# A change to a kernel

A Trainium2 kernel in raw Bass. Each change is traced through the code before it is run; then its result is given, and at the end why.

## The inputs

From the reference program:

~~~python
kernel_name = 'mk_gnn_preln_d4_gnn_r8_6fb394'
~~~

The reference program's inputs, by name, type and shape:

~~~text
x: float32 [6250, 96]
src: int32 [200000]
dst: int32 [200000]
edge_attr_32: float32 [200000, 32]
L0_gnn_W1_l: float32 [96, 96]
L0_gnn_b1: float32 [96]
L0_gnn_W1_r: float32 [96, 96]
L0_gnn_W2_l: float32 [96, 96]
L0_gnn_b2: float32 [96]
L0_gnn_W2_r: float32 [96, 96]
L1_gnn_W_self: float32 [96, 96]
L1_gnn_W_neigh: float32 [96, 96]
L1_gnn_b: float32 [96]
L2_gnn_W1_msg: float32 [96, 96]
L2_gnn_W1_edge: float32 [32, 96]
L2_gnn_W1_root: float32 [96, 96]
L2_gnn_b1: float32 [96]
L2_gnn_W2_msg: float32 [96, 96]
L2_gnn_W2_edge: float32 [32, 96]
L2_gnn_W2_root: float32 [96, 96]
L2_gnn_b2: float32 [96]
L3_gnn_W1: float32 [96, 96]
L3_gnn_b1: float32 [96]
L3_gnn_W2: float32 [96, 96]
L3_gnn_b2: float32 [96]
L3_gnn_gn1_w: float32 [96]
L3_gnn_gn1_b: float32 [96]
L3_gnn_gn1_a: float32 [96]
L3_gnn_gn2_w: float32 [96]
L3_gnn_gn2_b: float32 [96]
L3_gnn_gn2_a: float32 [96]
~~~

## The kernel

This version passes the check below. Parts that the changes do not touch are left out, as marked.

~~~python
from contextlib import ExitStack
import concourse.bass as bass
from concourse import mybir
P = 128
N, E, D, DE = 6250, 200000, 96, 32
TILES = -(-N // P)
NPAD = TILES * P
GROUP = 7
GROUPS = TILES // GROUP
HALF = 16
STEP = 2 * HALF
STEPS = -(-E // (P * STEP))
SLOTS = STEPS * STEP
TAIL = E - (P - 1) * SLOTS
MAIN, REST = 112, 15
QUAD = P // DE
BIG = 3.4028235e38
PAD_NODE = 8191
SRC_BITS = 13
WIN = 8
WINDOWS = NPAD // WIN
ROW = 32
ROWS = P * SLOTS // ROW
WIN_TILES = 3
# ... lines 25 to 30 stand in the diff
A_BUFS = 4
PARTS = 3
EPS = 1e-5
WEIGHTS = ["L0_gnn_W1_l", "L0_gnn_W1_r", "L0_gnn_W2_l", "L0_gnn_W2_r", "L1_gnn_W_self",
           "L1_gnn_W_neigh", "L2_gnn_W1_msg", "L2_gnn_W1_root", "L2_gnn_W2_msg",
           "L2_gnn_W2_root", "L3_gnn_W1", "L3_gnn_W2"]
BIASES = {"L0_gnn_W1_l": "L0_gnn_b1", "L0_gnn_W2_l": "L0_gnn_b2", "L1_gnn_W_self": "L1_gnn_b",
          "L2_gnn_W1_root": "L2_gnn_b1", "L2_gnn_W2_root": "L2_gnn_b2",
          "L3_gnn_W1": "L3_gnn_b1", "L3_gnn_W2": "L3_gnn_b2"}
NORMS = ["L3_gnn_gn1_w", "L3_gnn_gn1_b", "L3_gnn_gn1_a", "L3_gnn_gn2_w", "L3_gnn_gn2_b",
         "L3_gnn_gn2_a"]
STAGES = [
# ... lines 43 to 64 left out
    ("graphnorm", 1, "h2", "x"),
]
def numbered():
    seen = {}
    for i, s in enumerate(STAGES):
# ... lines 70 to 76 stand in the diff
    def __call__(self, ins):
# ... lines 78 to 87 stand in the diff
    return how, sum(s[2] == how for s in PASSES[:k])
def build(nc, a, out):
    f32, bf16, i32, f8 = mybir.dt.float32, mybir.dt.bfloat16, mybir.dt.int32, mybir.dt.float8e4
    ALU = mybir.AluOpType
    ACT = mybir.ActivationFunctionType
    AX = mybir.AxisListType
    with ExitStack() as ctx:
        def sb(name, shape, dt=f32):
            return ctx.enter_context(nc.sbuf_tensor(name, shape, dt))
        def sem(name):
            return ctx.enter_context(nc.semaphore(name))
# ... lines 99 to 105 stand in the diff
        h = sb("h_sb", [P, TILES, D])
        h2 = sb("h2_sb", [P, TILES, D])
        agg = sb("agg_sb", [P, TILES, D])
        tmp = sb("tmp_sb", [P, TILES, D])
        node_tile = {"x": x, "h": h, "h2": h2, "agg": agg, "agg2": tmp}
        src = sb("src_sb", [P, SLOTS + STEP], i32)
        dst_f = sb("dst_f", [P, SLOTS])
        keep = sb("keep", [P, SLOTS])
        idx_stage = sb("idx_stage", [P, 2, HALF], i32)
        keep_stage = sb("keep_stage", [P, 2, HALF])
        edge_buf = sb("edge_buf", [P, 2 * HALF * (2 * D + DE)])
# ... lines 117 to 122 left out
        eaT = sb("eaT", [P, 2, HALF // QUAD, P])
        fix_row = sb("fix_row", [P, D])
        fixed = sb("fixed", [P, D])
# ... lines 126 to 152 stand in the diff
            for v in shape[1:]:
                n *= v
            size = {f32: 4, i32: 4, bf16: 2, f8: 1}[dt]
            assert at * 4 + n * size <= TILES * D * 4 and n * size % 4 == 0
            v = tile[:, :, :].rearrange("p t f -> p (t f)")[0:shape[0], at:at + n * size // 4]
            v = v if dt == f32 else v.bitcast(dt)
            names = "abcd"[:len(shape) - 1]
            if len(names) == 1:
# ... lines 161 to 183 stand in the diff
        stat = sb("stat", [P, 2, TILES])
        prev_i = sb("prev_i", [P, 1], i32)
        col = sb("col", [P, 8])
        first_i = sb("first_i", [P, 1], i32)
        start_i = sb("start_i", [P, 1], i32)
        wide = sb("wide", [P, D])
        crossT = sb("crossT", [D, P])
# ... lines 191 to 199 left out
        ps = ctx.enter_context(nc.psum_tensor("ps", [P, 8, 512], f32))
        ps_nodeT = [ps[0:D, 2 * i:2 * i + 2, :].rearrange("p b (t n) -> p (b t) n", n=P)[:, 0:GROUP, :]
                    for i in range(2)]
        ps_out = ps[:, 4:6, :].rearrange("p b (t n) -> p (b t) n", n=P)[:, 0:GROUP, 0:D]
# ... lines 204 to 233 stand in the diff
        projected = sem("projected")
        drained = sem("drained")
# ... lines 236 to 257 left out
        eaT_ready = [sem(f"eaT_ready{i}") for i in range(2)]
        edge_ready = [sem(f"edge_ready{i}") for i in range(2)]
# ... lines 260 to 265 stand in the diff
        rows_ready = sem("rows_ready")
        win_gathered = [sem(f"win_gathered{i}") for i in range(2)]
        decoded_ready = sem("decoded_ready")
        dec_turned = sem("dec_turned")
        colsT_ready = sem("colsT_ready")
        build_hot = sem("build_hot")
        cells_ready = sem("cells_ready")
        cells_copied = sem("cells_copied")
        block_stored = sem("block_stored")
        stage_free = sem("stage_free")
# ... lines 276 to 281 left out
        a_used = [sem(f"a_used{i}") for i in range(A_BUFS)]
        acc_used = sem("acc_used")
        out_stored = sem("out_stored")
        marks = sem("marks")
        EDGE_PARTS = [(0, MAIN), (MAIN, P - 1), (P - 1, P)]
        def by_tile(v):
# ... lines 288 to 294 stand in the diff
        LAST_N = N - LAST * P
        block = ctx.enter_context(nc.Block())
        @block.sync
        def _(sp):
            def load_edges(to, v, done):
                for p0, p1 in EDGE_PARTS:
                    part = v[p0 * SLOTS:min(p1 * SLOTS, E)]
                    w = part.shape[0] // (p1 - p0)
                    sp.dma_start(to[p0:p1, 0:w], part.rearrange("(p s) -> p s", s=w)).then_inc(done, 16)
            def store_running(r, hf, q, n):
                sp.wait_ge(q["scanned"][hf], r + STEPS * n + 2)
                sp.dma_start(running_rows[:, bass.ds(r * (STEP * D) + hf * HALF * D, HALF * D)],
                             run[:, hf, :, :].rearrange("p s f -> p (s f)")).then_inc(q["stored"][hf], 16)
            def load_attributes(r, hf):
                at = bass.ds(r * (STEP * DE) + hf * HALF * DE, HALF * DE)
                for p0, p1 in EDGE_PARTS:
                    v = a["edge_attr_32"][p0 * SLOTS:p1 * SLOTS, :] if p1 < P else edge_tail
                    sp.dma_start(ea[p0:p1, hf, :, :].rearrange("p s f -> p (s f)"),
                                 v.rearrange("(p s) f -> p (s f)", s=SLOTS)[:, at]).then_inc(ea_loaded[hf], 16)
            sp.sem_inc(stage_free, 1)
            sp.wait_ge(zeroed, 1)
            for i, q in enumerate(sets.values()):
                for hf in range(2):
                    sp.dma_start(running_rows[:, (2 * i + hf) * HALF * D:(2 * i + hf + 1) * HALF * D],
                                 run[:, hf, :, :].rearrange("p s f -> p (s f)")).then_inc(q["stored"][hf], 16)
            load_edges(dst_i, a["dst"], dst_loaded)
# ... lines 321 to 329 stand in the diff
                         ).then_inc(loaded, 16)
            for i, name in enumerate(WEIGHTS):
                sp.dma_start(w_all[0:D, i, :], a[name]).then_inc(loaded, 16)
                if name in BIASES:
                    sp.dma_start(w_all[D:D + 1, i, :], a[BIASES[name]].unsqueeze(0)).then_inc(loaded, 16)
            for i, name in enumerate(("L2_gnn_W1_edge", "L2_gnn_W2_edge")):
                for q in range(QUAD):
# ... lines 337 to 359 stand in the diff
                if stage[0] != "edges":
                    continue
                how, n = place(k)
                q = sets[how]
                if how == "sum":
                    with sp.If(dense):
                        with sp.Fori(0, GROUPS) as r:
                            for b in range(GROUP):
                                uses = len(range(b % A_BUFS, GROUP, A_BUFS))
                                sp.wait_ge(a_used[b % A_BUFS], r * uses + uses * GROUPS * n + b // A_BUFS + 1)
# ... lines 370 to 378 left out
                else:
# ... lines 380 to 383 left out
                    with sp.Fori(0, STEPS - 1) as r:
                        for hf in range(2):
                            store_running(r, hf, q, n)
                            sp.wait_ge(ea_turned[hf], r + STEPS * n + 1)
                            load_attributes(r + 1, hf)
                    for hf in range(2):
                        store_running(STEPS - 1, hf, q, n)
            sp.wait_ge(stage_done, len(STAGES))
            sp.dma_start(by_tile(out[0:LAST * P, :]), x[:, 0:LAST, :]).then_inc(out_stored, 16)
            sp.dma_start(out[LAST * P:N, :], x[0:LAST_N, LAST, :]).then_inc(out_stored, 16)
# ... lines 394 to 422 stand in the diff
                        pool.wait_ge(q["table_stored"], 16 * (n + 1))
                        pool.wait_ge(q["idx_ready"][hf], r + (STEPS + 1) * n + 1)
                        pool.wait_ge(q["scanned"][hf], r + STEPS * n + 1)
                        pool.sem_inc(marks, 1)
                        for s in range(HALF):
                            gather(msg[:, hf, s, :], table, idx_stage[:, hf, s:s + 1], q["gathered"][n][hf])
                for hf in range(2):
                    pool.wait_ge(q["stored"][hf], 16 * STEPS * (n + 1) + 16)
# ... lines 431 to 448 left out
        @block.scalar
        def _(act):
# ... lines 451 to 470 stand in the diff
                if stage[0] in ("norm", "graphnorm"):
                    roots += 1
# ... lines 473 to 475 left out
                elif stage[0] == "project":
                    n = len(stage[1])
                    with act.Fori(0, GROUPS) as r:
                        act.wait_ge(transposed, r + GROUPS * k + 1)
                        for j, (name, _) in enumerate(stage[1]):
                            last = act.copy(node_stage[:, j, :, :],
                                            node_tile[name][:, bass.ds(r * GROUP, GROUP), :])
                        last.then_inc(staged, 1)
                        act.wait_ge(transposed, r + GROUPS * k + 2)
                        act.wait_ge(projected, r + GROUPS * k + 1)
                        for j in range(n):
                            last = act.copy(nodeT[0:D, j, :, :], ps_nodeT[j])
                        last.then_inc(lhs_ready, 1)
                elif stage[0] == "edges" and stage[2] == "max":
                    m = place(k)[1]
                    with act.Fori(0, STEPS) as r:
                        for hf in range(2):
                            act.wait_ge(ea_turned[hf], r + STEPS * m + 1)
                            act.wait_ge(edge_ready[hf], r + STEPS * m + 1)
# ... lines 495 to 539 stand in the diff
            dense = pe.value_load(ok_i[0:1, 0:1], min_val=0, max_val=1)
            def dense_pass(n):
                pe.wait_ge(parts_ready, n + 1)
                with pe.Fori(0, GROUPS) as r:
                    for b in range(GROUP):
# ... lines 545 to 548 left out
                        pe.sem_inc(marks, 1)
                        for t in range(TILES):
                            last = pe.matmul(ps[:, b, 0:PARTS * D], a_buf[:, buf, t, :],
# ... lines 552 to 560 left out
            for i, k, stage in numbered():
# ... lines 562 to 583 left out
                elif stage[0] == "edges":
# ... lines 585 to 590 left out
                    else:
                        with pe.Fori(0, STEPS) as r:
                            for hf in range(2):
# ... lines 594 to 602 left out
                                for g in range(HALF // QUAD):
                                    last = pe.matmul(ps_edge[:, g, :], eaT[:, hf, g, :],
# ... lines 605 to 609 left out
        def _(dve):
# ... lines 611 to 613 left out
            for s in (drained, edge_used, *sets["sum"]["scanned"], *sets["max"]["scanned"]):
                dve.sem_inc(s, 1)
            dve.sem_inc(acc_used, GROUP)
            dve.sem_inc(build_hot, 1)
            def end_stage(ins, i):
                ins.then_inc(stage_done, 1)
                dve.wait_ge(stage_done, i + 1)
            def over_tiles(v):
# ... lines 622 to 630 stand in the diff
            dve.wait_ge(ready, 1)
# ... lines 632 to 645 stand in the diff
            chain(dve.tensor_copy(prev_f, prev_i[:, :]))
            chain(dve.tensor_tensor(join, dst_f[:, 0:1], prev_f, ALU.is_equal))
            chain(dve.tensor_tensor(full, dst_f[:, 0:1], dst_f[:, SLOTS - 1:SLOTS], ALU.is_equal))
            chain(dve.tensor_tensor(cross, join, full, ALU.mult))
            chain(dve.tensor_scalar(scratch, dst_f[:, :], dst_f[:, 0:1], None, ALU.is_equal, ALU.add,
                                    accum_out=first_n))
            chain(dve.tensor_tensor(first_f, start_f, first_n, ALU.add))
# ... lines 653 to 701 stand in the diff
                key = win_keys[:, par, :]
                chain(dve.tensor_scalar(d, key, SRC_BITS, None, ALU.logical_shift_right))
                chain(dve.tensor_scalar(t, key, 7, 63, ALU.logical_shift_right, ALU.bitwise_and))
                if g >= 2:
                    dve.wait_ge(dec_turned, g - 1)
                chain(dve.scalar_tensor_tensor(out=decoded[:, par, 0, :], in0=d, scalar=float(TILES), in1=t,
# ... lines 708 to 735 stand in the diff
            dve.tensor_scalar(ok_i[:, :], ps_bad, 0.0, None, ALU.is_equal).then_inc(ok_ready, 1)
            dve.wait_ge(ok_ready, 1)
# ... lines 738 to 910 left out
~~~

## The check

Each version is built for the chip and then run in the instruction-level simulator with its race detector on. The run must end, and the outputs must be finite and agree with the reference within bounds. A version can fail by a data race, a semaphore race, a deadlock, NaN or inf, wrong values, a read of memory that it has not written, or a refusal by the build. The simulator fills memory that was never written with NaN and refuses most reads of bytes that still belong to an earlier tile.

## Change 1, to the kernel above

~~~diff
--- before.py
+++ after.py
@@ -25,6 +25,7 @@
 WIN_ROWS = WIN_TILES * P // ROW
 WIN_GROUP = 112
 WIN_GROUPS = WINDOWS // WIN_GROUP
+WIN_BLOCKS = TILES // WIN_GROUPS
 QUARTER = 4
 CELLS = WIN * TILES
 MAX_COUNT = 16.0
@@ -70,7 +71,7 @@
         yield i, seen.get(s[0], 0), s
         seen[s[0]] = seen.get(s[0], 0) + 1
 PASSES = [s for s in STAGES if s[0] == "edges"]
-LOADS = 3 + 4 + len(WEIGHTS) + len(BIASES) + 2 * QUAD + len(NORMS)
+LOADS = 2 + len(WEIGHTS) + len(BIASES) + 2 * QUAD + len(NORMS)
 class Chain:
     def __init__(self, engine, sem):
         self.engine, self.sem, self.n, self.reg, self.per = engine, sem, 0, None, 0
@@ -78,10 +79,11 @@
         self.n += 1
         ins.then_inc(self.sem, 1)
         self.engine.wait_ge(self.sem, self.n if self.reg is None else self.reg * self.per + self.n)
-    def enter(self, reg, per):
-        self.reg, self.per, self.at = reg, per, self.n
+    def enter(self, reg, per, first=0):
+        self.reg, self.per, self.at, self.first = reg, per, self.n, first
+        self.n -= first * per
     def leave(self, trips):
-        assert self.n == self.at + self.per
+        assert self.n == self.at + self.per - self.first * self.per
         self.n, self.reg = self.at + self.per * trips, None
 def place(k):
     how = PASSES[k][2]
@@ -99,7 +101,8 @@
         table = nc.dram_tensor("table", (NPAD, D), f32, kind="Internal").ap()
         running = nc.dram_tensor("running", (P * SLOTS, D), f32, kind="Internal").ap()
         keys = nc.dram_tensor("keys", (ROWS, ROW), i32, kind="Internal").ap()
-        starts = nc.dram_tensor("starts", (NPAD + WIN,), i32, kind="Internal").ap()
+        sample_rows = nc.dram_tensor("sample_rows", (P, SLOTS // ROW), f32, kind="Internal").ap()
+        starts = nc.dram_tensor("starts", (NPAD + 1,), f32, kind="Internal").ap()
         adjacency = nc.dram_tensor("adjacency", (TILES, P, TILES * P // 2), bf16, kind="Internal").ap()
         edge_tail = nc.dram_tensor("edge_tail", (SLOTS, DE), f32, kind="Internal").ap()
         x = sb("x_sb", [P, TILES, D])
@@ -126,27 +129,30 @@
         chainT = sb("chainT", [D, P + 1])
         ident = sb("ident", [P, P])
         ones = sb("ones", [P, P])
-        upto = sb("upto", [P, P])
         iota_i = sb("iota_i", [P, P], i32)
         iota_b = sb("iota_b", [P, P], bf16)
-        zeros_b = sb("zeros_b", [P, P], bf16)
         over = sb("over", [P, 4 * TILES])
         neg_max = sb("neg_max", [P, 1])
         bad = sb("bad", [P, 2])
         ok_i = sb("ok_i", [P, 1], i32)
         edges_i = sb("edges_i", [1, 1], i32)
         win_i = sb("win_i", [WIN_GROUP, WIN_GROUPS], i32)
-        start_w = sb("start_w", [WIN_GROUP, WIN_GROUPS], i32)
-        next_w = sb("next_w", [WIN_GROUP, WIN_GROUPS], i32)
-        row_w = sb("row_w", [WIN_GROUP, WIN_GROUPS], i32)
+        v_w = sb("v_w", [WIN_GROUP, WIN_GROUPS])
+        v_n = sb("v_n", [P, TILES])
+        node_i = sb("node_i", [P, TILES], i32)
+        samples = sb("samples", [P, TILES])
+        firsts = sb("firsts", [P, P])
+        find_w = [sb(f"find_w{i}", [WIN_GROUP, WIN_GROUPS]) for i in range(2)]
+        find_n = [sb(f"find_n{i}", [P, TILES]) for i in range(2)]
+        idx_w = sb("idx_w", [WIN_GROUP, WIN_GROUPS], i32)
+        idx_n = sb("idx_n", [P, TILES], i32)
         need_w = sb("need_w", [WIN_GROUP, WIN_GROUPS])
         base_w = sb("base_w", [WIN_GROUP, WIN_GROUPS])
         ramp = sb("ramp", [WIN_GROUP, WIN_GROUPS, WIN_ROWS], i32)
-        row_f = sb("row_f", [WIN_GROUP, WIN_GROUPS])
         ramp_f = sb("ramp_f", [WIN_GROUP, WIN_GROUPS, WIN_ROWS])
         rows_w = sb("rows_w", [WIN_GROUP, WIN_GROUPS, WIN_ROWS], i32)
         cols = sb("cols", [P, 2, WIN_TILES, P // WIN])
-        start_n = sb("start_n", [P, TILES], i32)
+        start_n = sb("start_n", [P, TILES])
         iota_c = sb("iota_c", [P, CELLS], mybir.dt.int16)
         def inside(tile, at, shape, dt):
             n = 1
@@ -161,23 +167,23 @@
                 return v
             return v.rearrange(f"p ({' '.join(names)}) -> p {' '.join(names)}",
                                **{c: m for c, m in zip(names, shape[1:])})
-        dst_lo = inside(h2, 0, [P, SLOTS], bf16)
-        dst_hi = inside(h2, SLOTS // 2, [P, SLOTS], bf16)
-        key_i = inside(h2, SLOTS, [P, SLOTS], i32)
-        lo_hot = inside(agg, 0, [P, 2, HALF, P], bf16)
-        hi_hot = inside(agg, HALF * P, [P, 2, HALF, TILES], bf16)
-        win_keys = inside(h, 0, [WIN_GROUP, 2, WIN_TILES * P], i32)
-        win_tmp = inside(h, 2 * WIN_TILES * P, [WIN_GROUP, 2, WIN_TILES * P], i32)
-        decoded = inside(agg, 0, [WIN_GROUP, 2, 2, WIN_TILES * P], f32)
+        part_i = inside(agg, 0, [P, SLOTS], i32)
+        key_i = inside(h2, 0, [P, SLOTS], i32)
+        near_w = inside(agg, SLOTS, [WIN_GROUP, WIN_GROUPS, P], f32)
+        samples_w = inside(agg, SLOTS + WIN_GROUPS * P, [WIN_GROUP, WIN_GROUPS, SLOTS // ROW], f32)
+        keys_w = inside(agg, 2 * SLOTS, [WIN_GROUP, WIN_GROUPS, ROW], i32)
+        near_n = inside(tmp, SLOTS, [P, TILES, P], bf16)
+        samples_n = inside(x, 0, [P, TILES, SLOTS // ROW], f32)
+        keys_n = inside(x, TILES * TILES, [P, TILES, ROW], i32)
+        a_stage = inside(h, 0, [P, TILES, P], f8)
+        win_keys = inside(h, SLOTS, [WIN_GROUP, 2, WIN_TILES * P], i32)
+        win_tmp = inside(h, SLOTS + 2 * WIN_TILES * P, [WIN_GROUP, 2, WIN_TILES * P], i32)
+        decoded = inside(h, SLOTS + 4 * WIN_TILES * P, [WIN_GROUP, 2, 2, WIN_TILES * P], f32)
         colsT = inside(h2, 0, [P, 2, WIN_TILES, WINDOWS], f32)
         cell_hot = inside(tmp, 0, [P, 2, QUARTER * WIN_TILES, CELLS], bf16)
         low_hot = inside(agg, 0, [P, 2, QUARTER * WIN_TILES, P], bf16)
-        a_stage = inside(h, 0, [P, TILES, P], f8)
         junk = inside(agg, QUARTER * WIN_TILES * P, [P, 2, QUARTER * CELLS], f32)
         count = sb("count", [P, TILES])
-        total = sb("total", [P, TILES])
-        before = sb("before", [P, TILES])
-        end_f = sb("end_f", [P, TILES])
         end_i = sb("end_i", [P, TILES], i32)
         some = sb("some", [P, TILES])
         mean_scale = sb("mean_scale", [P, TILES])
@@ -204,30 +210,26 @@
         ps_outw = ps[:, 4:6, :].rearrange("p b (t n) -> p (b t) n", n=P)
         ps_eaT = [ps[:, i, :].rearrange("p (q n) -> p q n", n=P) for i in range(2)]
         ps_edge = ps[:, 2:6, 0:QUAD * D]
-        ps_dec = ps[:, 0:4, 0:WIN_TILES * WIN_GROUP].rearrange("p (b v) (k n) -> p b v k n", v=2, n=WIN_GROUP)
+        ps_dec = ps[:, 0:2 * WIN_TILES, CELLS:CELLS + WIN_GROUP].rearrange("p (v k) n -> p v k n", v=2)
         ps_cells = ps[:, :, 0:CELLS].rearrange("p (b w) c -> p b w c", b=2)
-        ps_acc = ps[:, 0:2, 0:PARTS * D]
         ps_bad = ps[:, 7, 0:1]
-        ps_count = ps[:, 6, 0:TILES]
-        ps_cum = ps[:, 6, 64:64 + TILES]
-        ps_tot = ps[:, 6, 128:128 + TILES]
+        ps_firsts = ps[:, 6, 0:P]
         ps_lastT = ps[0:D, 7, 0:P]
         ps_carry = ps[:, 7, 128:128 + D]
         ps_stat = ps[:, 7, 256:256 + D]
         stage_done = sem("stage_done")
         dve_done = sem("dve_done")
         loaded = sem("loaded")
+        src_loaded = sem("src_loaded")
+        x_loaded = sem("x_loaded")
+        nodes_found = sem("nodes_found")
         dst_loaded = sem("dst_loaded")
         zeroed = sem("zeroed")
         ready = sem("constants_ready")
         pool_made = sem("pool_made")
-        hot_ready = sem("hot_ready")
-        hot_used = sem("hot_used")
-        count_ready = sem("count_ready")
-        count_copied = sem("count_copied")
-        cum_ready = sem("cum_ready")
         wide_ready = sem("wide_ready")
         wideT_ready = sem("wideT_ready")
+        crossT_copied = sem("crossT_copied")
         staged = sem("staged")
         transposed = sem("transposed")
         lhs_ready = sem("lhs_ready")
@@ -260,6 +262,10 @@
         edge_used = sem("edge_used")
         keys_made = sem("keys_made")
         keys_stored = sem("keys_stored")
+        firsts_wide = sem("firsts_wide")
+        firsts_turned = sem("firsts_turned")
+        find_ready = sem("find_ready")
+        found = [sem(f"found{i}") for i in range(4)]
         starts_made = sem("starts_made")
         starts_stored = sem("starts_stored")
         starts_loaded = sem("starts_loaded")
@@ -288,7 +294,6 @@
             return v.rearrange("(t p) f -> p t f", p=P)
         running_rows = running.rearrange("(p s) f -> p (s f)", p=P)
         dst_i = tmp[:, :, :].bitcast(i32).rearrange("p t f -> p (t f)")[:, 0:SLOTS]
-        part_i = agg[:, :, :].bitcast(i32).rearrange("p t f -> p (t f)")[:, 0:SLOTS]
         scratch = h[:, :, :].rearrange("p t f -> p (t f)")[:, 0:SLOTS]
         valid, prev_f, join, full, cross, first_n, first_f, start_f = (col[:, i:i + 1] for i in range(8))
         LAST = TILES - 1
@@ -321,9 +326,10 @@
             with nc.allow_non_contiguous_dma(reason="one word for each partition"):
                 sp.dma_start(prev_i[1:P, :], a["dst"][SLOTS - 1:(P - 1) * SLOTS:SLOTS].unsqueeze(1)
                              ).then_inc(dst_loaded, 16)
-            load_edges(src, a["src"], loaded)
-            sp.dma_start(x[:, 0:LAST, :], by_tile(a["x"][0:LAST * P, :])).then_inc(loaded, 16)
-            sp.dma_start(x[0:LAST_N, LAST, :], a["x"][LAST * P:N, :]).then_inc(loaded, 16)
+            load_edges(src, a["src"], src_loaded)
+            sp.wait_ge(keys_made, 1)
+            sp.dma_start(keys.rearrange("(p r) c -> p (r c)", p=P), key_i).then_inc(keys_stored, 16)
+            sp.dma_start(sample_rows, samples[:, :]).then_inc(keys_stored, 16)
             sp.dma_start(edge_tail[0:TAIL, :], a["edge_attr_32"][E - TAIL:E, :]).then_inc(loaded, 16)
             sp.dma_start(edge_tail[TAIL:SLOTS, :].rearrange("(p q) f -> p (q f)", p=64),
                          run[0:64, :, :, :].rearrange("p a s f -> p (a s f)")[:, 0:(SLOTS - TAIL) * DE // 64]
@@ -337,23 +343,23 @@
                     sp.dma_start(w_edge[q * DE:(q + 1) * DE, i, q, :], a[name]).then_inc(loaded, 16)
             for i, name in enumerate(NORMS):
                 sp.dma_start(norm_p[:, i, :], a[name].unsqueeze(0).to_broadcast([P, D])).then_inc(loaded, 16)
-            sp.wait_ge(keys_made, 1)
-            sp.dma_start(keys.rearrange("(p r) c -> p (r c)", p=P), key_i).then_inc(keys_stored, 16)
+            def store_blocks(first, end):
+                with sp.Fori(first, end) as r:
+                    sp.wait_ge(cells_copied, r * 4 + 4 + 2)
+                    sp.sem_inc(marks, 1)
+                    sp.dma_start(adjacency[bass.ds(r, 1), :, :].rearrange("a p n -> (a p) n"),
+                                 a_stage.rearrange("p t n -> p (t n)").bitcast(bf16)).then_inc(block_stored, 16)
+                    sp.wait_ge(block_stored, r * 16 + 16)
+                    sp.sem_inc(stage_free, 1)
+            store_blocks(0, 5 * WIN_BLOCKS)
             sp.wait_ge(starts_made, 1)
             with nc.allow_non_contiguous_dma(reason="single words: one for each node"):
-                sp.dma_start(starts[0:NPAD].rearrange("(t p) -> p t", p=P), start_n[:, :]).then_inc(starts_stored, 16)
-                sp.dma_start(starts[NPAD:NPAD + 1].unsqueeze(0), edges_i[:, :]).then_inc(starts_stored, 16)
+                sp.dma_start(starts[1:NPAD + 1].rearrange("(t p) -> p t", p=P), find_n[1][:, :]
+                             ).then_inc(starts_stored, 16)
+                sp.dma_start(starts[0:1].unsqueeze(0), keep[0:1, 0:1]).then_inc(starts_stored, 16)
                 sp.wait_ge(starts_stored, 32)
-                for to, first in ((start_w, 0), (next_w, WIN)):
-                    sp.dma_start(to[:, :], starts[first:first + NPAD].rearrange("(g w e) -> w g e", w=WIN_GROUP, e=WIN)
-                                 [:, :, 0]).then_inc(starts_loaded, 16)
-            with sp.Fori(0, TILES) as r:
-                sp.wait_ge(cells_copied, r * 4 + 4 + 2)
-                sp.sem_inc(marks, 1)
-                sp.dma_start(adjacency[bass.ds(r, 1), :, :].rearrange("a p n -> (a p) n"),
-                             a_stage.rearrange("p t n -> p (t n)").bitcast(bf16)).then_inc(block_stored, 16)
-                sp.wait_ge(block_stored, r * 16 + 16)
-                sp.sem_inc(stage_free, 1)
+                sp.dma_start(start_n[:, :], starts[0:NPAD].rearrange("(t p) -> p t", p=P)).then_inc(starts_loaded, 16)
+            store_blocks(5 * WIN_BLOCKS, TILES)
             sp.wait_ge(ok_ready, 1)
             dense = sp.value_load(ok_i[0:1, 0:1], min_val=0, max_val=1)
             for i, k, stage in numbered():
@@ -394,29 +400,38 @@
             sp.wait_ge(out_stored, 32)
         @block.gpsimd
         def _(pool):
-            pool.memset(ident[:, :], 0.0)
-            pool.memset(upto[:, :], 1.0).then_inc(pool_made, 1)
+            pool.memset(ident[:, :], 0.0).then_inc(pool_made, 1)
             pool.wait_ge(pool_made, 1)
             pool.affine_select(out=ident[:, :], in_=ident[:, :], compare_op=ALU.not_equal, fill=1.0,
                                base=0, pattern=[[-1, P]], channel_multiplier=1)
-            pool.affine_select(out=upto[:, :], in_=upto[:, :], compare_op=ALU.is_ge, fill=0.0,
-                               base=0, pattern=[[1, P]], channel_multiplier=-1)
             pool.iota(iota_i[:, :], pattern=[[1, P]], base=0, channel_multiplier=0)
             pool.iota(iota_c[:, :], pattern=[[1, CELLS]], base=0, channel_multiplier=0)
             pool.iota(win_i[:, :], pattern=[[WIN_GROUP, WIN_GROUPS]], base=0, channel_multiplier=1)
             pool.iota(ramp[:, :, :], pattern=[[0, WIN_GROUPS], [1, WIN_ROWS]], base=0, channel_multiplier=0)
+            pool.iota(node_i[:, :], pattern=[[P, TILES]], base=1, channel_multiplier=1)
             pool.iota(start_i[:, :], pattern=[[0, 1]], base=0, channel_multiplier=SLOTS).then_inc(ready, 1)
             def gather(to, frm, idx, done):
                 pool.indirect_dma_start(to, None, frm, bass.IndirectOffsetOnAxis(ap=idx, axis=0)
                                         ).then_inc(done, 16)
+            pool.wait_ge(keys_stored, 32)
+            for i, (to, frm, idx) in enumerate(((samples_w, sample_rows, idx_w), (keys_w, keys, idx_w))):
+                pool.wait_ge(find_ready, i + 1)
+                for g in range(WIN_GROUPS):
+                    gather(to[:, g, :], frm, idx[:, g:g + 1], found[i])
             pool.wait_ge(rows_ready, 1)
-            pool.wait_ge(keys_stored, 16)
             for g in range(WIN_GROUPS):
                 if g >= 2:
                     pool.wait_ge(decoded_ready, g - 1)
                 for row in range(WIN_ROWS):
                     gather(win_keys[:, g % 2, row * ROW:(row + 1) * ROW], keys, rows_w[:, g, row:row + 1],
                            win_gathered[g % 2])
+            for i, (to, frm) in enumerate(((samples_n, sample_rows), (keys_n, keys))):
+                pool.wait_ge(find_ready, i + 3)
+                for t in range(TILES):
+                    gather(to[:, t, :], frm, idx_n[:, t:t + 1], found[i + 2])
+            pool.wait_ge(nodes_found, 1)
+            pool.dma_start(x[:, 0:LAST, :], by_tile(a["x"][0:LAST * P, :])).then_inc(x_loaded, 16)
+            pool.dma_start(x[0:LAST_N, LAST, :], a["x"][LAST * P:N, :]).then_inc(x_loaded, 16)
             def edge_pass(q, n):
                 with pool.Fori(0, STEPS) as r:
                     for hf in range(2):
@@ -451,20 +466,23 @@
             for s in (lhs_ready, *eaT_ready):
                 act.sem_inc(s, 1)
             act.sem_inc(cells_copied, 2)
+            def copy_keys(g):
+                act.wait_ge(dec_turned, g + 1)
+                act.copy(colsT[:, :, :, g * WIN_GROUP:(g + 1) * WIN_GROUP], ps_dec).then_inc(colsT_ready, 1)
+            copy_keys(0)
             for g in range(WIN_GROUPS):
-                act.wait_ge(dec_turned, g + 1)
-                act.copy(colsT[:, :, :, g * WIN_GROUP:(g + 1) * WIN_GROUP], ps_dec[:, g % 2, :, :, :]
-                         ).then_inc(colsT_ready, 1)
-            with act.Fori(0, TILES) as r:
-                act.wait_ge(stage_free, r + 1)
-                for c in range(4):
-                    cells = ps_cells[:, c % 2, :, :]
-                    act.wait_ge(cells_ready, r * 4 + c + 3)
-                    act.activation(junk[:, c % 2, :].rearrange("p (w c) -> p w c", c=CELLS), cells, ACT.Relu,
-                                   bias=neg_max[:, :], accum_out=over[:, bass.ds(r * 4 + c, 1)])
-                    act.copy(a_stage[:, :, c * 32:(c + 1) * 32].rearrange("p t (w d) -> p w d t", d=WIN),
-                             cells.rearrange("p w (d t) -> p w d t", t=TILES), saturate=False
-                             ).then_inc(cells_copied, 1)
+                if g + 1 < WIN_GROUPS:
+                    copy_keys(g + 1)
+                with act.Fori(g * WIN_BLOCKS, (g + 1) * WIN_BLOCKS) as r:
+                    act.wait_ge(stage_free, r + 1)
+                    for c in range(4):
+                        cells = ps_cells[:, c % 2, :, :]
+                        act.wait_ge(cells_ready, r * 4 + c + 3)
+                        act.activation(junk[:, c % 2, :].rearrange("p (w c) -> p w c", c=CELLS), cells, ACT.Relu,
+                                       bias=neg_max[:, :], accum_out=over[:, bass.ds(r * 4 + c, 1)])
+                        act.copy(a_stage[:, :, c * 32:(c + 1) * 32].rearrange("p t (w d) -> p w d t", d=WIN),
+                                 cells.rearrange("p w (d t) -> p w d t", t=TILES), saturate=False
+                                 ).then_inc(cells_copied, 1)
             roots = 0
             for i, k, stage in numbered():
                 act.wait_ge(stage_done, i)
@@ -495,45 +513,43 @@
                             act.copy(eaT[:, hf, :, :], ps_eaT[hf]).then_inc(eaT_ready[hf], 1)
         @block.tensor
         def _(pe):
-            for s in (transposed, projected, hot_used, *edge_ready, *a_used):
+            for s in (transposed, projected, *edge_ready, *a_used):
                 pe.sem_inc(s, 1)
             pe.sem_inc(cells_ready, 2)
             pe.wait_ge(ready, 1)
             pe.wait_ge(zeroed, 1)
-            pe.matmul(ps_count, zeros_b[:, :], zeros_b[:, 0:TILES], start=True, stop=False)
-            with pe.Fori(0, STEPS) as r:
-                for hf in range(2):
-                    pe.wait_ge(hot_ready, r * 2 + hf + 1)
-                    for s in range(HALF):
-                        last = pe.matmul(ps_count, lo_hot[:, hf, s, :], hi_hot[:, hf, s, :],
-                                         start=False, stop=False)
-                    last.then_inc(hot_used, 1)
-            pe.matmul(ps_count, zeros_b[:, :], zeros_b[:, 0:TILES], start=False, stop=True).then_inc(count_ready, 1)
-            pe.wait_ge(count_copied, 1)
-            pe.matmul(ps_cum, upto[:, :], count[:, :], start=True, stop=True)
-            pe.matmul(ps_tot, ones[:, :], count[:, :], start=True, stop=True).then_inc(cum_ready, 1)
+            pe.wait_ge(firsts_wide, 1)
+            pe.transpose(ps_firsts, firsts[:, :], ident[:, :]).then_inc(firsts_turned, 1)
             pe.wait_ge(wide_ready, 1)
             pe.transpose(ps_lastT, wide[:, :], ident[:, :]).then_inc(wideT_ready, 1)
-            for g in range(WIN_GROUPS):
+            def turn_keys(g):
                 pe.wait_ge(decoded_ready, g + 1)
-                if g >= 2:
-                    pe.wait_ge(colsT_ready, g - 1)
+                if g:
+                    pe.wait_ge(colsT_ready, g)
+                    if g >= 2:
+                        pe.wait_ge(cells_copied, 4 * WIN_BLOCKS * (g - 1) + 2)
+                else:
+                    pe.wait_ge(crossT_copied, 1)
                 for v in range(2):
                     for j in range(WIN_TILES):
-                        last = pe.transpose(ps_dec[:, g % 2, v, j, :], decoded[:, g % 2, v, j * P:(j + 1) * P],
+                        last = pe.transpose(ps_dec[:, v, j, :], decoded[:, g % 2, v, j * P:(j + 1) * P],
                                             ident[0:WIN_GROUP, 0:WIN_GROUP])
                 last.then_inc(dec_turned, 1)
-            pe.wait_ge(colsT_ready, WIN_GROUPS)
-            with pe.Fori(0, TILES) as r:
-                for c in range(4):
-                    pe.wait_ge(build_hot, r * 4 + c + 2)
-                    pe.wait_ge(cells_copied, r * 4 + c + 1)
-                    for w in range(QUARTER):
-                        for j in range(WIN_TILES):
-                            m = j * QUARTER + w
-                            last = pe.matmul(ps_cells[:, c % 2, w, :], low_hot[:, c % 2, m, :],
-                                             cell_hot[:, c % 2, m, :], start=(j == 0), stop=(j == WIN_TILES - 1))
-                    last.then_inc(cells_ready, 1)
+            turn_keys(0)
+            for g in range(WIN_GROUPS):
+                if g + 1 < WIN_GROUPS:
+                    turn_keys(g + 1)
+                pe.wait_ge(colsT_ready, min(g + 2, WIN_GROUPS))
+                with pe.Fori(g * WIN_BLOCKS, (g + 1) * WIN_BLOCKS) as r:
+                    for c in range(4):
+                        pe.wait_ge(build_hot, r * 4 + c + 2)
+                        pe.wait_ge(cells_copied, r * 4 + c + 1)
+                        for w in range(QUARTER):
+                            for j in range(WIN_TILES):
+                                m = j * QUARTER + w
+                                last = pe.matmul(ps_cells[:, c % 2, w, :], low_hot[:, c % 2, m, :],
+                                                 cell_hot[:, c % 2, m, :], start=(j == 0), stop=(j == WIN_TILES - 1))
+                        last.then_inc(cells_ready, 1)
             pe.wait_ge(bad_ready, 1)
             pe.matmul(ps_bad, ones[:, :], bad[:, 0:1], start=True, stop=True).then_inc(bad_summed, 1)
             pe.wait_ge(ok_ready, 1)
@@ -622,9 +638,9 @@
                 return v.unsqueeze(1).to_broadcast([P, TILES, D])
             def over_features(v):
                 return v.unsqueeze(2).to_broadcast([P, TILES, D])
-            for v, value in ((src, 0), (dst_i, PAD_NODE), (prev_i, -1), (zeros_b, 0.0), (ones, 1.0),
+            for v, value in ((src, 0), (dst_i, PAD_NODE), (prev_i, -1), (ones, 1.0),
                              (w_edge, 0.0), (w_all[D:D + 1, :, :], 0.0), (nodeT[D:D + 1, :, :, :], 1.0),
-                             (chainT[:, 0:1], 0.0), (edge_buf, 0.0), (bad, 0.0), (neg_max, -MAX_COUNT), (edges_i, E), (x[:, LAST, :], 0.0), (keep[:, 0:1], 0.0)):
+                             (chainT[:, 0:1], 0.0), (edge_buf, 0.0), (bad, 0.0), (neg_max, -MAX_COUNT), (keep[:, 0:1], 0.0)):
                 last = dve.memset(v if isinstance(v, bass.AP) else v[tuple(slice(None) for _ in v.shape)], value)
             last.then_inc(zeroed, 1)
             dve.wait_ge(zeroed, 1)
@@ -632,14 +648,47 @@
             chain(dve.tensor_copy(iota_b[:, :], iota_i[:, :]))
             dve.wait_ge(dst_loaded, 64)
             chain(dve.tensor_copy(dst_f[:, :], dst_i))
-            dve.wait_ge(loaded, 16 * LOADS)
+            dve.tensor_copy(firsts[:, :], dst_f[:, 0:1].to_broadcast([P, P])).then_inc(firsts_wide, 1)
+            dve.tensor_copy(samples[:, :], dst_f[:, 0:SLOTS:ROW])
+            dve.wait_ge(src_loaded, 48)
             chain(dve.tensor_scalar(part_i, dst_i, SRC_BITS, None, ALU.logical_shift_left))
             dve.tensor_tensor(key_i, part_i, src[:, 0:SLOTS], ALU.bitwise_or).then_inc(keys_made, 1)
-            dve.wait_ge(keys_made, 1)
-            chain(dve.tensor_scalar(part_i, dst_i, 7, None, ALU.arith_shift_right))
-            chain(dve.tensor_copy(dst_hi[:, :], part_i))
-            chain(dve.tensor_scalar(part_i, dst_i, P - 1, None, ALU.bitwise_and))
-            chain(dve.tensor_copy(dst_lo[:, :], part_i))
+            def below(near, table_row, v, rows):
+                shape = [near.shape[0], near.shape[1], near.shape[2]]
+                chain(dve.tensor_tensor(near, table_row, v.unsqueeze(2).to_broadcast(shape), ALU.is_lt))
+                chain(dve.tensor_reduce(rows, near, AX.X, ALU.add))
+            def find_partition(v, near, find):
+                n, g = v.shape[0], v.shape[1]
+                below(near, firsts[0:n, :].unsqueeze(1).to_broadcast([n, g, P]), v, find[0][:, :])
+                chain(dve.tensor_scalar(find[0][:, :], find[0][:, :], -1.0, 0.0, ALU.add, ALU.max))
+            def find_row(v, rows, find, idx):
+                below(rows, rows, v, find[1][:, :])
+                chain(dve.tensor_scalar(find[1][:, :], find[1][:, :], -1.0, 0.0, ALU.add, ALU.max))
+                chain(dve.scalar_tensor_tensor(out=find[0][:, :], in0=find[0][:, :], scalar=float(SLOTS // ROW),
+                                               in1=find[1][:, :], op0=ALU.mult, op1=ALU.add))
+                dve.tensor_copy(idx[:, :], find[0][:, :]).then_inc(find_ready, 1)
+            def count_below(v, rows_i, near, find):
+                chain(dve.tensor_scalar(rows_i, rows_i, SRC_BITS, None, ALU.logical_shift_right))
+                below(near, rows_i, v, find[1][:, :])
+            chain(dve.tensor_scalar(v_w[:, :], win_i[:, :], float(WIN), None, ALU.mult))
+            chain(dve.tensor_copy(v_n[:, :], node_i[:, :]))
+            dve.wait_ge(firsts_turned, 1)
+            chain(dve.tensor_copy(firsts[:, :], ps_firsts))
+            find_partition(v_w[:, :], near_w, find_w)
+            dve.tensor_copy(idx_w[:, :], find_w[0][:, :]).then_inc(find_ready, 1)
+            find_partition(v_n[:, :], near_n, find_n)
+            dve.wait_ge(found[0], 16 * WIN_GROUPS)
+            find_row(v_w[:, :], samples_w, find_w, idx_w)
+            chain(dve.tensor_copy(ramp_f[:, :, :], ramp[:, :, :]))
+            chain(dve.tensor_scalar(base_w[:, :], win_i[:, :], -float(CELLS), None, ALU.mult))
+            dve.wait_ge(found[1], 16 * WIN_GROUPS)
+            count_below(v_w[:, :], keys_w, near_w[:, :, 0:ROW], find_w)
+            chain(dve.tensor_scalar(find_w[1][:, :], find_w[1][:, :], float(ROW), None, ALU.is_ge))
+            chain(dve.tensor_tensor(find_w[0][:, :], find_w[0][:, :], find_w[1][:, :], ALU.add))
+            dve.tensor_tensor(rows_w[:, :, :], ramp_f[:, :, :],
+                              find_w[0][:, :].unsqueeze(2).to_broadcast([WIN_GROUP, WIN_GROUPS, WIN_ROWS]), ALU.add
+                              ).then_inc(rows_ready, 1)
+            dve.tensor_copy(idx_n[:, :], find_n[0][:, :]).then_inc(find_ready, 1)
             chain(dve.tensor_tensor(keep[:, 1:SLOTS], dst_f[:, 1:SLOTS], dst_f[:, 0:SLOTS - 1], ALU.is_equal))
             chain(dve.tensor_copy(start_f, start_i[:, :]))
             chain(dve.tensor_scalar(valid, start_f, float(LAST_N * SLOTS), None, ALU.is_lt))
@@ -653,49 +702,9 @@
             chain(dve.tensor_scalar(first_f, first_f, -1.0, None, ALU.add))
             chain(dve.tensor_copy(first_i[:, :], first_f))
             dve.tensor_copy(wide[:, :], cross.to_broadcast([P, D])).then_inc(wide_ready, 1)
-            with dve.Fori(0, STEPS) as r:
-                for hf in range(2):
-                    at = bass.ds(r * STEP + hf * HALF, HALF)
-                    if hf == 0:
-                        dve.wait_ge(hot_used, r * 2 + 1)
-                    dve.tensor_tensor(lo_hot[:, hf, :, :], iota_b[:, :].unsqueeze(1).to_broadcast([P, HALF, P]),
-                                      dst_lo[:, at].unsqueeze(2).to_broadcast([P, HALF, P]), ALU.is_equal)
-                    dve.tensor_tensor(hi_hot[:, hf, :, :],
-                                      iota_b[:, 0:TILES].unsqueeze(1).to_broadcast([P, HALF, TILES]),
-                                      dst_hi[:, at].unsqueeze(2).to_broadcast([P, HALF, TILES]), ALU.is_equal
-                                      ).then_inc(hot_ready, 1)
-            dve.wait_ge(count_ready, 1)
-            dve.tensor_copy(count[:, :], ps_count).then_inc(count_copied, 1)
-            dve.wait_ge(count_copied, 1)
-            dve.wait_ge(cum_ready, 1)
-            chain(dve.tensor_copy(total[:, :], ps_tot))
-            chain(dve.tensor_tensor_scan(before[:, :], ones[:, 0:TILES], total[:, :], 0.0, ALU.mult, ALU.add))
-            chain(dve.tensor_tensor(before[:, :], before[:, :], total[:, :], ALU.subtract))
-            chain(dve.tensor_tensor(end_f[:, :], before[:, :], ps_cum, ALU.add))
-            chain(dve.tensor_scalar(end_f[:, :], end_f[:, :], -1.0, 0.0, ALU.add, ALU.max))
-            chain(dve.tensor_copy(end_i[:, :], end_f[:, :]))
-            chain(dve.tensor_scalar(some[:, :], count[:, :], 0.0, None, ALU.is_gt))
-            chain(dve.tensor_scalar(mean_scale[:, :], count[:, :], 1.0, None, ALU.max))
-            chain(dve.reciprocal(mean_scale[:, :], mean_scale[:, :]))
-            chain(dve.tensor_tensor(mean_scale[:, :], mean_scale[:, :], some[:, :], ALU.mult))
             dve.wait_ge(wideT_ready, 1)
-            chain(dve.tensor_copy(crossT[:, :], ps_lastT))
-            chain(dve.tensor_tensor(before[:, :], before[:, :], ps_cum, ALU.add))
-            chain(dve.tensor_tensor(before[:, :], before[:, :], count[:, :], ALU.subtract))
-            dve.tensor_copy(start_n[:, :], before[:, :]).then_inc(starts_made, 1)
-            dve.wait_ge(starts_loaded, 32)
-            chain(dve.tensor_scalar(row_w[:, :], start_w[:, :], 5, None, ALU.arith_shift_right))
-            chain(dve.tensor_copy(row_f[:, :], row_w[:, :]))
-            chain(dve.tensor_copy(ramp_f[:, :, :], ramp[:, :, :]))
-            dve.tensor_tensor(rows_w[:, :, :], ramp_f[:, :, :],
-                              row_f[:, :].unsqueeze(2).to_broadcast([WIN_GROUP, WIN_GROUPS, WIN_ROWS]), ALU.add
-                              ).then_inc(rows_ready, 1)
-            chain(dve.scalar_tensor_tensor(out=need_w[:, :], in0=row_w[:, :], scalar=-float(ROW), in1=next_w[:, :],
-                                           op0=ALU.mult, op1=ALU.add))
-            chain(dve.tensor_scalar(need_w[:, :], need_w[:, :], float(WIN_TILES * P), None, ALU.is_gt))
-            chain(dve.tensor_reduce(bad[0:WIN_GROUP, 0:1], need_w[:, :], AX.X, ALU.max))
-            chain(dve.tensor_scalar(base_w[:, :], win_i[:, :], -float(CELLS), None, ALU.mult))
-            for g in range(WIN_GROUPS):
+            dve.tensor_copy(crossT[:, :], ps_lastT).then_inc(crossT_copied, 1)
+            def decode(g):
                 par = g % 2
                 d, t = win_tmp[:, 0, :], win_tmp[:, 1, :]
                 dve.wait_ge(win_gathered[par], 16 * WIN_ROWS * (g // 2 + 1))
@@ -708,28 +717,55 @@
                                                op0=ALU.mult, op1=ALU.add))
                 chain(dve.tensor_scalar(decoded[:, par, 0, :], decoded[:, par, 0, :], base_w[:, g:g + 1], None,
                                         ALU.add))
+                chain(dve.tensor_scalar(need_w[:, g:g + 1], decoded[:, par, 0, WIN_TILES * P - 1:WIN_TILES * P],
+                                        float(CELLS), None, ALU.is_lt))
                 chain(dve.tensor_scalar(d, key, P - 1, None, ALU.bitwise_and))
                 dve.tensor_copy(decoded[:, par, 1, :], d).then_inc(decoded_ready, 1)
                 dve.wait_ge(decoded_ready, g + 1)
-            dve.wait_ge(colsT_ready, WIN_GROUPS)
-            with dve.Fori(0, TILES) as r:
-                chain.enter(r, 1)
-                dve.wait_ge(build_hot, r * 4 + 1)
-                chain(dve.tensor_copy(cols[:, :, :, :], colsT[:, :, :, bass.ds(r * (P // WIN), P // WIN)]))
-                for c in range(4):
-                    dve.wait_ge(cells_ready, r * 4 + c + 1)
-                    for j in range(WIN_TILES):
-                        for w in range(QUARTER):
-                            dve.tensor_scalar(cell_hot[:, c % 2, j * QUARTER + w, :], iota_c[:, :],
-                                              cols[:, 0, j, c * QUARTER + w:c * QUARTER + w + 1], None, ALU.is_equal)
-                    dve.tensor_tensor(
-                        low_hot[:, c % 2, :, :].rearrange("p (j w) n -> p j w n", w=QUARTER),
-                        iota_b[:, :].unsqueeze(1).unsqueeze(1).to_broadcast([P, WIN_TILES, QUARTER, P]),
-                        cols[:, 1, :, c * QUARTER:(c + 1) * QUARTER].unsqueeze(3)
-                        .to_broadcast([P, WIN_TILES, QUARTER, P]), ALU.is_equal).then_inc(build_hot, 1)
-                chain.leave(TILES)
+            decode(0)
+            for g in range(WIN_GROUPS):
+                if g + 1 < WIN_GROUPS:
+                    decode(g + 1)
+                dve.wait_ge(colsT_ready, g + 1)
+                with dve.Fori(g * WIN_BLOCKS, (g + 1) * WIN_BLOCKS) as r:
+                    chain.enter(r, 1, g * WIN_BLOCKS)
+                    dve.wait_ge(build_hot, r * 4 + 1)
+                    chain(dve.tensor_copy(cols[:, :, :, :], colsT[:, :, :, bass.ds(r * (P // WIN), P // WIN)]))
+                    for c in range(4):
+                        dve.wait_ge(cells_ready, r * 4 + c + 1)
+                        for j in range(WIN_TILES):
+                            for w in range(QUARTER):
+                                dve.tensor_scalar(cell_hot[:, c % 2, j * QUARTER + w, :], iota_c[:, :],
+                                                  cols[:, 0, j, c * QUARTER + w:c * QUARTER + w + 1], None, ALU.is_equal)
+                        dve.tensor_tensor(
+                            low_hot[:, c % 2, :, :].rearrange("p (j w) n -> p j w n", w=QUARTER),
+                            iota_b[:, :].unsqueeze(1).unsqueeze(1).to_broadcast([P, WIN_TILES, QUARTER, P]),
+                            cols[:, 1, :, c * QUARTER:(c + 1) * QUARTER].unsqueeze(3)
+                            .to_broadcast([P, WIN_TILES, QUARTER, P]), ALU.is_equal).then_inc(build_hot, 1)
+                    chain.leave(WIN_BLOCKS)
+                if g == 2:
+                    dve.wait_ge(found[2], 16 * TILES)
+                    find_row(v_n[:, :], samples_n, find_n, idx_n)
+                if g == 3:
+                    dve.wait_ge(found[3], 16 * TILES)
+                    count_below(v_n[:, :], keys_n, samples_n[:, :, 0:ROW], find_n)
+                    dve.scalar_tensor_tensor(out=find_n[1][:, :], in0=find_n[0][:, :], scalar=float(ROW),
+                                             in1=find_n[1][:, :], op0=ALU.mult, op1=ALU.add).then_inc(starts_made, 1)
+                    dve.wait_ge(starts_made, 1)
+                    dve.memset(x[:, LAST, :], 0.0).then_inc(nodes_found, 1)
+                    chain(dve.tensor_scalar(find_n[0][:, :], find_n[1][:, :], -1.0, 0.0, ALU.add, ALU.max))
+                    chain(dve.tensor_copy(end_i[:, :], find_n[0][:, :]))
+            dve.wait_ge(starts_loaded, 16)
+            chain(dve.tensor_tensor(count[:, :], find_n[1][:, :], start_n[:, :], ALU.subtract))
+            chain(dve.tensor_scalar(some[:, :], count[:, :], 0.0, None, ALU.is_gt))
+            chain(dve.tensor_scalar(mean_scale[:, :], count[:, :], 1.0, None, ALU.max))
+            chain(dve.reciprocal(mean_scale[:, :], mean_scale[:, :]))
+            chain(dve.tensor_tensor(mean_scale[:, :], mean_scale[:, :], some[:, :], ALU.mult))
+            dve.wait_ge(loaded, 16 * LOADS)
+            dve.wait_ge(x_loaded, 32)
             dve.wait_ge(cells_copied, 4 * TILES + 2)
             dve.wait_ge(block_stored, 16 * TILES)
+            chain(dve.tensor_reduce(bad[0:WIN_GROUP, 0:1], need_w[:, :], AX.X, ALU.max))
             chain(dve.tensor_reduce(bad[:, 1:2], over[:, :], AX.X, ALU.max))
             dve.tensor_tensor(bad[:, 0:1], bad[:, 0:1], bad[:, 1:2], ALU.max).then_inc(bad_ready, 1)
             dve.wait_ge(bad_summed, 1)
~~~

### Trace

**Step 1. Inventory, in diff order.**
- Constants: `WIN_BLOCKS = TILES // WIN_GROUPS` is 49 // 7 = 7. `LOADS` loses 5.
- `Chain.enter` takes `first`, and `leave` adjusts its assert.
- DRAM: `sample_rows` (128, 49) is new; `starts` becomes f32 with 6273 words.
- SBUF: `upto`, `zeros_b`, `start_w`, `next_w`, `row_w`, `row_f`, `total`, `before`, `end_f` go. `v_w`, `v_n`, `node_i`, `samples`, `firsts`, `find_w`, `find_n`, `idx_w`, `idx_n` come.
- `inside` views are re-laid over x, h, h2, agg, tmp.
- PSUM: `ps_dec` moves to banks 0-5, columns 392-503; `ps_firsts` is bank 6. The count views go.
- Semaphores: `src_loaded`, `x_loaded`, `nodes_found`, `crossT_copied`, `firsts_wide`, `firsts_turned`, `find_ready`, `found[4]` come; the hot and count ones go.
- SP: keys and samples are stored early, and block stores are split at 35.
- Pool: gathers for `samples_w`, `keys_w`, windows, `samples_n`, `keys_n`, then the x loads.
- ACT, PE, DVE: key turning is interleaved with seven loops of seven blocks, and the node search sits inside DVE's loop.

**Step 2. View sizes.** The limit is 49*96 = 4704 words. `near_n` is 1568 + 3136 = 4704. `decoded` starts at 1568 + 1536 = 3104 and ends at 4640. `keys_n` starts at 2401 and ends at 3969, below `x[:, LAST, :]` at 4608. `colsT` is 2*3*784 = 4704, and `junk` ends at 1536 + 3136 = 4672. Every assert in `inside` holds.

**Step 3. Load counts.** `LOADS` is 2 + 12 + 7 + 8 + 6 = 35. Two are the `edge_tail` loads; three src loads now go to `src_loaded`, waited at 48, and two x loads go to `x_loaded`, waited at 32. The totals match.

**Step 4. Chain with a first trip.** In loop g, `enter(r, 1, 7g)` lowers n by 7g. The one chained instruction makes the wait r + n0 - 7g + 1. At r = 7g this is n0 + 1, and at r = 7g + 6 it is n0 + 7. `leave(7)` sets n0 + 7. The assert compares n0 - 7g + 1 with n0 + 1 - 7g, so it holds.

**Step 5. Is the window search right?** `find_partition` counts `firsts` less than v, then subtracts 1 and clamps at 0. It picks the partition, then one of 49 samples, then counts within 32 keys. `ALU.is_ge` against 32 moves to the next row when the whole row is below v. For the last window, v = 6264, all 200000 real keys are below it, and the row is 6249 + 1 = 6250. With the ramp's 11 the last row is 6261, inside 6272. Nodes use v = n + 1, so the result is the end of node n, and `starts[1:NPAD + 1]` stores it shifted. The numbers agree.

**Step 6. First gathers on Pool.** Pool waits `keys_stored` 32, supplied by SP's two stores after `keys_made` 1. `find_ready` reaches 1 at the first `idx_w` copy, and `found[0]` gets 7*16 = 112, the value DVE waits for. `find_row` brings `find_ready` to 2, and `found[1]` gets 112. Then comes `rows_ready`, and the `idx_n` copy gives 3. `idx_w` is rewritten only after `found[0]` is full, so the first gathers have finished with their indices. No circle so far.

**Step 7. PSUM sharing of `ps_dec` with `ps_cells`.** Both use banks 0-5. PE's `turn_keys(g)` for g >= 2 waits `cells_copied` at 28(g - 1) + 2, which is every cell of loops 0 to g - 2. PE then waits `colsT_ready` at min(g + 2, 7) before issuing cells, so ACT's `copy_keys(g + 1)` has finished its read. DVE reads only bank 6 and bank 7, and `crossT_copied` guards the start of turning. The semaphores keep the engines apart.

**Step 8. Can Pool run ahead far enough for the node gathers?** Pool's window loop is `for g in range(WIN_GROUPS)`, with `if g >= 2: pool.wait_ge(decoded_ready, g - 1)`. The waits are:
- g = 2: 1
- g = 3: 2
- g = 4: 3
- g = 5: 4
- g = 6: 5

The gathers of `samples_n` come after this loop in Pool's program, behind `pool.wait_ge(find_ready, i + 3)`. They cannot be issued until `decoded_ready` is 5.

**Step 9. DVE's side.** `decode(g)` ends with one increment of `decoded_ready` and a wait for g + 1. DVE runs:
- `decode(0)`: value 1.
- g = 0: `decode(1)` gives 2, then blocks 0-6.
- g = 1: `decode(2)` gives 3, then blocks 7-13.
- g = 2: `decode(3)` gives 4, then blocks 14-20.
- still in g = 2: `dve.wait_ge(found[2], 16 * TILES)`, that is 784.

The next increment comes from `decode(4)`, at the head of g = 3, beyond this wait. `found[2]` is incremented only by the `samples_n` gathers. Pool stands at g = 6 waiting for 5 with the value 4. DVE waits for Pool, and Pool waits for DVE.

**Step 10. Could anything break the circle?** The printed DVE preamble raises `drained`, `edge_used`, the scanned semaphores, `acc_used` and `build_hot`, not `decoded_ready`. The opening lines of the DVE block are left out, but an extra increment would also let PE's `wait_ge(decoded_ready, g + 1)` pass early. The waited value 5 is really needed, since `win_keys[:, 0]` for g = 6 is read by `decode(4)`. The indentation of `if g == 2:` puts it inside the g loop, after the Fori. Nothing printed releases either engine, whatever the timing.

**Step 11. Do blocks 0-20 run that far?** DVE's loop g waits `colsT_ready` g + 1. PE's loop 2 needs `colsT_ready` 4, which needs `decode(3)`, already done. ACT needs `stage_free` r + 1, raised by SP's `store_blocks(0, 35)`. Gathers 0-5 are issued once `decoded_ready` is 4, so `win_gathered` serves `decode(3)`. DVE therefore does reach the `found[2]` wait. PE then sits in `turn_keys(4)` waiting for 5 as well, and SP waits for block 21.

**Step 12. Remaining places.** The copy into `samples` has no increment of its own, but VectorE is strict FIFO and the later `key_i` instruction carries `keys_made` behind a chained wait. The x loads wait for `nodes_found`, after the last reads of `samples_n` and `keys_n`. Neither gives an earlier failure.

**Step 13. Weighing.** The search arithmetic, views and PSUM handover hold. The circle between DVE's `found[2]` wait in g = 2 and Pool's `decoded_ready` 5 wait at g = 6 is certain on every schedule. The forecast is a hang after block 20, before any output is stored.

Verdict before the run: it deadlocks (chance of passing: 3 in 100).

### Result

The version deadlocked.

~~~text
DeadlockException: Deadlock detected!
simulate(): machine quiescent with 13 timeline(s) still parked — deadlock:
  Core 0: DVE waits for PL, PL waits for DVE.
  The program has branches, so an instruction said to be still to come may never run.
  Core 0: DVE is stuck at I-7514 (TensorTensor, kernel.py:658): found2 (Sem182) is 0 and must be >= 784. PL I-1099 (DMACopy, kernel.py:414) would add 16, but comes 25 instructions after I-1061, where PL is stuck; 48 more instructions would add to it.
  Core 0: PL is stuck at I-1061 (RegisterMove, just before kernel.py:414): decoded_ready (Sem190) is 4 and must be >= 5. DVE I-7537 (TensorCopy, kernel.py:723) would add 1, but comes 12 instructions after I-7514, w
~~~

## Trying a fix

Steps 8 and 9 found this circle: DVE's `found2` is 0 of 784 at `g == 2`, and Pool's `decoded_ready` is 4 of 5 ahead of the node gathers. `decode(4)` must precede the wait; shifting both search stages one loop preserves Pool's window order.

~~~diff
--- before.py
+++ after.py
@@ -744,8 +744,8 @@
                             .to_broadcast([P, WIN_TILES, QUARTER, P]), ALU.is_equal).then_inc(build_hot, 1)
                     chain.leave(WIN_BLOCKS)
-                if g == 2:
+                if g == 3:
                     dve.wait_ge(found[2], 16 * TILES)
                     find_row(v_n[:, :], samples_n, find_n, idx_n)
-                if g == 3:
+                if g == 4:
                     dve.wait_ge(found[3], 16 * TILES)
                     count_below(v_n[:, :], keys_n, samples_n[:, :, 0:ROW], find_n)
~~~

Before the new `found[2]` wait, `decode(4)` raises `decoded_ready` to 5, so Pool finishes its window gathers and issues the node gathers. `find_row` then raises `find_ready` to 4 for the second set. SP stores blocks 0 to 34 without `starts_made`, which now follows DVE's block 34. No buffer or total changes. The main risk is a race or wrong search result that the early hang hid in this large change. Chance of passing: 82 in 100.

The patched version passed the check.

The run confirms that the exchange completes with the search stages in trips 3 and 4; the patched version was not run on a chip. The patch cures the fault and keeps the search inside the block loops. It gives up one loop of lead for `starts_made`, `nodes_found` and the x loads behind it. By the code, the first changed condition alone already removes the circle; the two changed conditions were not run apart.

## Why change 1 failed

The rule comes from the code: each engine runs its own stream in order, so a wait cannot be met by work that another engine issues only after an increment standing behind that wait. Before the change DVE decoded all windows before the block loops, and Pool had no node gathers for DVE to wait on. A chip would hang too: the Trainium skill's page "Debugging Trainium Hangs" lists unsatisfiable semaphore waits as a cause.

The trace in hindsight. The forecast before the first run was right; steps 8 and 9 decided it. The message also bears out that DVE did reach the `found[2]` wait, as step 11 claimed.

Step 11 gives a wrong reason in one place: "Gathers 0-5 are issued once `decoded_ready` is 4, so `win_gathered` serves `decode(3)`". It is `decode(3)` that raises the count to 4; the gathers of g = 3 need only `decoded_ready` 2, raised by `decode(1)`.

Step 10 touched left-out opening lines of the DVE block; the value 4 in the message settles that no extra increment was there. The trace named no second fault, and the patched version passed without showing one.

To carry over. When an engine waits for work of another engine that it also feeds, compare the count that it has raised before the wait with the highest count that the other engine needs before it issues that work. If the wait is then moved later, recount what every other engine must do before it waits for the result.
